# A change to a kernel

A Trainium2 kernel in raw Bass. Each change is traced through the code before it is run; then its result is given, and at the end why.

## The inputs

From the reference program:

~~~python
kernel_name = 'mk_perceiver_d4_seqx_r4_8d9d63'
~~~

The reference program's inputs, by name, type and shape:

~~~text
x: float32 [16, 64, 256]
ctx_1024: float32 [16, 1601, 256]
mask_Bx1x1xS2_fk0: float32 [16, 1, 1, 1601]
mask_BxS2_ik0: int32 [16, 1601]
L0_xattn_Wq: float32 [256, 256]
L0_xattn_bq: float32 [256]
L0_xattn_Wk: float32 [256, 256]
L0_xattn_bk: float32 [256]
L0_xattn_Wv: float32 [256, 256]
L0_xattn_bv: float32 [256]
L0_xattn_Wo: float32 [256, 256]
L0_xattn_bo: float32 [256]
L0_attn_qkv_w: float32 [768, 256]
L0_attn_proj_w: float32 [256, 256]
L0_attn_proj_b: float32 [256]
L0_attn_slopes: float32 [16]
L0_ffn_gate_w: float32 [64, 256]
L0_ffn_gate_bias: float32 [64]
L0_ffn_Wg: float32 [64, 176, 256]
L0_ffn_Wu: float32 [64, 176, 256]
L0_ffn_Wd: float32 [64, 256, 176]
L0_ffn_Sg: float32 [352, 256]
L0_ffn_Su: float32 [352, 256]
L0_ffn_Sd: float32 [256, 352]
L1_xattn_Wq: float32 [256, 256]
L1_xattn_bq: float32 [256]
L1_xattn_Wk: float32 [256, 256]
L1_xattn_bk: float32 [256]
L1_xattn_Wv: float32 [256, 256]
L1_xattn_bv: float32 [256]
L1_xattn_Wo: float32 [256, 256]
L1_xattn_bo: float32 [256]
L1_attn_Wq: float32 [256, 1024]
L1_attn_Wk: float32 [256, 1024]
L1_attn_Wv: float32 [256, 1024]
L1_attn_Wo: float32 [1024, 256]
L1_ffn_fast_b: float32 [16, 16]
L1_ffn_w_fc: float32 [1024, 256]
L1_ffn_w_proj: float32 [256, 1024]
L1_ffn_u: float32 [1024, 16]
L1_ffn_v: float32 [16, 256]
L1_ffn_gate: float32 []
L2_xattn_Wq: float32 [256, 256]
L2_xattn_bq: float32 [256]
L2_xattn_Wk: float32 [256, 256]
L2_xattn_bk: float32 [256]
L2_xattn_Wv: float32 [256, 256]
L2_xattn_bv: float32 [256]
L2_xattn_Wh: float32 [256, 256]
L2_xattn_bh: float32 [256]
L2_attn_lower_bound: float32 [256]
L2_attn_W_in: float32 [256, 768]
L2_attn_b_in: float32 [768]
L2_attn_W_out: float32 [256, 256]
L2_attn_b_out: float32 [256]
L2_attn_gamma: float32 [256]
L2_attn_beta: float32 [256]
L2_ffn_router_w: float32 [256, 14]
L2_ffn_w1: float32 [14, 256, 512]
L2_ffn_b1: float32 [14, 512]
L2_ffn_w2: float32 [14, 512, 256]
L2_ffn_b2: float32 [14, 256]
L3_xattn_Wq: float32 [256, 256]
L3_xattn_bq: float32 [256]
L3_xattn_Wk: float32 [256, 256]
L3_xattn_bk: float32 [256]
L3_xattn_Wv: float32 [256, 256]
L3_xattn_bv: float32 [256]
L3_xattn_Wo: float32 [256, 256]
L3_xattn_bo: float32 [256]
L3_attn_Wq: float32 [256, 256]
L3_attn_bq: float32 [256]
L3_attn_Wk: float32 [256, 256]
L3_attn_bk: float32 [256]
L3_attn_Wv: float32 [256, 256]
L3_attn_bv: float32 [256]
L3_ffn_W1: float32 [1024, 256]
L3_ffn_b1: float32 [1024]
L3_ffn_W2: float32 [256, 1024]
L3_ffn_b2: float32 [256]
L3_ffn_scale: float32 []
~~~

## The kernel

This version passes the check below. Parts that the changes do not touch are left out, as marked.

~~~python
from contextlib import ExitStack, contextmanager
import numpy as np
import concourse.bass as bass
from concourse import mybir
F32 = mybir.dt.float32
I32 = mybir.dt.int32
F32R = mybir.dt.float32r
ALU = mybir.AluOpType
ACT = mybir.ActivationFunctionType
AX = mybir.AxisListType
P = 128
B, S, D = 16, 64, 256
TOK = B * S
TILES = TOK // P
KC = D // P
HALF = 512
# ... lines 17 to 24 left out
def stage(nc, names):
    sems = [nc.alloc_semaphore(f"{n}_{nc.next_id()}") for n in names.split()]
    with ExitStack() as mem:
        block = mem.enter_context(nc.Block())
        yield (block, *sems)
    nc.clear_and_free_semaphores(sems)
    nc.all_engine_barrier()
def spread(ap, shape):
    return ap.to_broadcast(list(shape))
class Net:
    def __init__(self, nc, dram, ctx):
        self.nc, self.dram = nc, dram
        self.ctx = ctx
        self.x = self.sb("x_tok", [P, TILES, D])
        self.xnT = self.sb("xnT", [P, KC, TOK])
        self.actT = self.sb("actT", [P, KC, TOK])
        self.ident = self.sb("ident", [P, P])
# ... lines 42 to 48 left out
        self.ps = [whole[i // 2][:, (i % 2) * 1024:(i % 2) * 1024 + 1024] for i in range(4)]
# ... lines 50 to 55 left out
    def sb(self, name, shape, dt=F32, ctx=None):
        return (ctx or self.ctx).enter_context(self.nc.sbuf_tensor(name, shape, dt))
    def bank(self, i):
        return self.ps[i // 2][:, (i % 2) * 512:(i % 2) * 512 + 512]
# ... lines 60 to 63 left out
        def _(sp):
            sp.dma_start(net.x[:], d["x"].rearrange("(t p) n -> p t n", p=P)).then_inc(loaded, 16)
            sp.dma_start(net.ident[:], d["ident"]).then_inc(loaded, 16)
            sp.dma_start(net.stack2[:], d["stack2"]).then_inc(loaded, 16)
            sp.dma_start(net.parity[:], d["parity"]).then_inc(loaded, 16)
            sp.dma_start(net.swap[:], d["swap16"]).then_inc(loaded, 16)
            sp.wait_ge(loaded, 80)
        @block.vector
        def _(dve):
            nc.vector.memset(net.eps[:], EPS).then_inc(eps_set, 1)
            nc.vector.memset(net.ones[:], 1.0).then_inc(eps_set, 1)
            dve.wait_ge(eps_set, 2)
def norm(net, tag, src, gamma=None, beta=None):
# ... lines 77 to 87 left out
            def _(sp):
                sp.dma_start(gb[:, 0:KC], d[gamma]).then_inc(cols, 16)
                sp.dma_start(gb[:, KC:2 * KC], d[beta]).then_inc(cols, 16)
# ... lines 91 to 118 left out
        def _(pe):
            for t in range(TILES):
                pe.wait_ge(xn_ready, t + 1)
                for c in range(KC):
                    last = nc.tensor.transpose(net.bank(t % 8)[:, c * P:(c + 1) * P],
                                               xn[:, t, c * P:(c + 1) * P], net.ident[:])
                last.then_inc(turned, 1)
def project(net, tag, w, bias, chunks=KC, extra=None, src=None, w_sb=None, out=None):
# ... lines 127 to 129 left out
        wsb = w_sb or net.sb(tag + "_w", [P, chunks, D], ctx=mem)
        brow = net.sb(tag + "_b", [1, D], ctx=mem)
        @block.sync
        def _(sp):
            if not w_sb:
                sp.dma_start(wsb[:], d[w].rearrange("(c p) n -> p c n", p=P)).then_inc(w_in, 16)
            if bias:
                sp.dma_start(brow[:], d[bias]).then_inc(w_in, 16)
            if out is not None:
                for t in range(TILES):
                    sp.wait_ge(added, t + 1)
                    sp.dma_start(out[t * P:(t + 1) * P, :], net.x[:, t, :]).then_inc(stored, 16)
                sp.wait_ge(stored, 16 * TILES)
# ... lines 143 to 157 left out
        def _(dve):
            for t in range(TILES):
                dve.wait_ge(made, t + 1)
                nc.vector.tensor_tensor(net.x[:, t, :], net.x[:, t, :], net.bank(t % 8)[:, 0:D],
                                        ALU.add).then_inc(added, 1)
# ... lines 163 to 172 left out
        def _(sp):
            sp.dma_start(w[:], d[wq].rearrange("(c p) n -> p c n", p=P)).then_inc(w_in, 16)
            sp.dma_start(col[:], d[bq]).then_inc(w_in, 16)
            if mask:
                sp.dma_start(m[:].bitcast(I32) if mask == "mask_int" else m[:], d[mask]).then_inc(m_in, 16)
                sp.wait_ge(m_high, 1)
                sp.wait_ge(m_low, 1)
                sp.dma_start(m_rows, m_parts[:].bitcast(F32)).then_inc(stored, 16)
                sp.wait_ge(stored, 16)
        @block.tensor
        def _(pe):
            pe.wait_ge(w_in, 32)
            for c in range(KC):
                for h in range(2):
                    for k in range(KC):
                        last = nc.tensor.matmul(net.bank(2 * c + h), w[:, k, c * P:(c + 1) * P],
                                                net.xnT[:, k, h * HALF:(h + 1) * HALF], start=(k == 0), stop=(k == KC - 1))
                last.then_inc(full, 1)
# ... lines 191 to 207 left out
        def _(act):
            if mask:
                act.wait_ge(m_full, 1)
                nc.scalar.activation(m_parts[:, 0], m[:], ACT.Copy).then_inc(m_high, 1)
            act.wait_ge(bias_scaled, 1)
            act.wait_ge(full, 2)
            nc.scalar.activation(qT[:, 1], net.ps[1], ACT.Identity, scale=0.25, bias=scaled[:, 0:1]).then_inc(q_ready, 1)
def cross_attention(net, tag, wk, bk, wv, bv, qT, m_rows):
# ... lines 216 to 218 left out
    WINDOW = 48
    GROUPS = [(0, 4), (4, 7), (7, 10), (10, 13)]
# ... lines 221 to 229 left out
    with ExitStack() as mem, stage(nc, names) as (
# ... lines 231 to 234 left out
        wh = net.sb(tag + "_wh", [P, 2, KC, D], F32R, ctx=mem)
        wl = net.sb(tag + "_wl", [P, 2, KC, D], F32R, ctx=mem)
# ... lines 237 to 263 left out
        def inside(b):
            return 0 <= b < B
# ... lines 266 to 270 left out
        def after(eng, sem, n, most):
            n = upto(n, most)
            if n > 0:
                eng.wait_ge(sem, n)
# ... lines 275 to 293 left out
        def _(sp):
# ... lines 295 to 298 left out
            def load_masks(b, u):
                rows = m_rows[bass.ds(b, 1)].rearrange("o r n -> r (o n)")
# ... lines 301 to 321 left out
        def _(pool):
            def split_low(b, u, k):
                pool.wait_ge(high_done, 2 * b + k + 1)
                nc.gpsimd.tensor_tensor(cl[:, u, k, 0:CTX], staged(b, k), ch[:, u, k, 0:CTX], ALU.subtract).then_inc(low_done, 1)
# ... lines 326 to 337 left out
        def _(pe):
# ... lines 339 to 380 left out
            def maxima(b, u, c, g, into):
# ... lines 382 to 391 left out
                for j in range(4):
                    r = slice(32 * j, 32 * j + 32)
                    last = nc.tensor.matmul(into[j][:, 0:hi - lo], qb[r, u, c], kT[r, c, lo:hi], start=not masked, stop=True,
                                            skip_group_check=masked)
# ... lines 396 to 415 left out
            def attend(u, c, e, bank):
                for t in range(KEY_TILES):
                    w = P if t < KEY_TILES - 1 else LAST_KEYS
                    for j in range(4):
                        at = (4 * c + j) * WINDOW + 16 * e
# ... lines 421 to 425 left out
            def cycle(b, u, c, g):
                k = CYCLES * b + 4 * c + g
                half = 2 * b + c
                mine, other = sets[g % 2], sets[1 - g % 2]
                if inside(b):
# ... lines 431 to 434 left out
                if inside(mb):
                    wait_free(*before(b, c, g))
                    maxima(mb, mu, mc, mg, other)
                pb, pu = (b, u) if c else (b - 1, 1 - u)
                first = 0
                if g == 0 and inside(pb):
                    pe.wait_ge(exp_done, 4 * k + 1 if inside(b) else 4 * B * CYCLES)
                    if c == 1:
                        pe.wait_ge(v_taken, VALUES * pb + VALUES)
                    attend(pu, 1 - c, 0, mine[0])
                    first = 1
                if inside(b + 1):
# ... lines 447 to 452 stand in the diff
                    pe.wait_ge(z_ready, half + 2)
                    nc.tensor.transpose(mine[3][:, 0:P], z[:].rearrange("p j r -> p (j r)").bitcast(F32),
                                        net.ident[:]).then_inc(z_turned, 1)
                if g == 1 and c == 0 and inside(b - 1):
                    if inside(b):
                        pe.wait_ge(exp_done, 4 * k + 4)
                    pe.wait_ge(o_taken, 4 * half)
                    nc.tensor.matmul(mine[3][:, 0:KC * S], net.swap[:], den[:].rearrange("p c s -> p (c s)"), start=True,
                                     stop=True).then_inc(den_full, 1)
                piece = value_piece(b, u, c, g)
                if piece and inside(piece[0]):
# ... lines 464 to 471 stand in the diff
                        cycle(b, u, c, g)
            pe.wait_ge(w_low, 1)
            pe.wait_ge(pad_set, 2)
            pe.wait_ge(shift_set, 2 + masked)
            pe.wait_ge(sums_set, 2)
            each_batch(one)
        @block.vector
        def _(dve):
            def take_max(b, u, c, g, src, cycle_no):
# ... lines 481 to 486 left out
                half = 2 * b + c
                dve.wait_ge(max_done, unit + 1)
                nc.vector.tensor_reduce(negmax[:], pm[:, c], AX.X, ALU.max, negate=True).then_inc(z_step, 1)
                dve.wait_ge(z_step, 2 * half + 1)
                nc.vector.tensor_copy(z[:, :, 2], negmax[:]).then_inc(z_step, 1)
                dve.wait_ge(z_step, 2 * half + 2)
                nc.vector.tensor_tensor(z[:, :, 3], negmax[:], z[:, :, 2], ALU.subtract).then_inc(z_ready, 1)
            def take_output(half, c, bank, divided):
                dve.wait_ge(pv_full, half + 1)
                after(dve, out_ready, divided, B)
                for e in range(2):
# ... lines 498 to 502 left out
                    else:
                        dve.wait_ge(o_taken, 4 * half + 2)
                        nc.vector.scalar_tensor_tensor(num[:, c], src, own, num[:, c], ALU.mult, ALU.add).then_inc(o_taken, 1)
                        nc.vector.scalar_tensor_tensor(den[:, c], src, rest, den[:, c], ALU.mult, ALU.add).then_inc(o_taken, 1)
# ... lines 507 to 516 left out
            def divide(b, bank):
# ... lines 518 to 521 left out
                nc.vector.tensor_tensor(net.actT[:, 0:KC, bass.ds(b * S, S)], num[:], rec[:], ALU.mult).then_inc(out_ready, 1)
# ... lines 523 to 526 left out
            def one(b, u):
                for c in range(KC):
                    for g in range(4):
                        k = CYCLES * b + 4 * c + g
                        half = 2 * b + c
                        mine = sets[g % 2]
                        mb, mu, mc, mg = max_unit(b, u, c, g)
                        if inside(mb):
                            take_max(mb, mu, mc, mg, net.quads[1 - g % 2], k)
                        pb = b if c else b - 1
                        if g == 1 and c == 0 and inside(b - 1):
# ... lines 538 to 547 stand in the diff
            nc.vector.memset(z[:].bitcast(F32), 0.0).then_inc(shift_set, 1)
            if masked:
                dve.wait_ge(shift_set, 2)
                nc.vector.memset(z[:, :, 0:2].bitcast(F32), 1.0).then_inc(shift_set, 1)
            nc.vector.memset(ch[:, :, :, CTX:EVEN].bitcast(F32), 0.0).then_inc(pad_set, 1)
            nc.vector.memset(cl[:, :, :, CTX:EVEN].bitcast(F32), 0.0).then_inc(pad_set, 1)
            dve.wait_ge(w_high, 1)
            nc.vector.tensor_tensor(wl[:], raw_w, wh[:], ALU.subtract).then_inc(w_low, 1)
# ... lines 556 to 559 left out
            dve.wait_ge(out_ready, B)
        @block.scalar
        def _(act):
            def one(b, u):
                for c in range(KC):
                    for g in range(4):
                        k = CYCLES * b + 4 * c + g
                        half = 2 * b + c
                        mine = sets[g % 2]
                        lo, hi = GROUPS[g]
                        if inside(b):
                            act.wait_ge(s_full, k + 1)
                            for j in range(4):
                                nc.scalar.activation(probabilities(c, j, lo, hi).rearrange("p t q -> p (t q)"),
                                                     mine[j][:, 0:(hi - lo) * P], ACT.Exp).then_inc(exp_done, 1)
# ... lines 575 to 579 left out
                        if g == 3 and inside(b + c):
                            act.wait_ge(z_turned, half + 2)
                            nc.scalar.activation(nm[:, 1 - c], mine[3][:, 0:P], ACT.Copy).then_inc(nm_ready, 1)
                        if g == 2 and inside(b + 2):
                            split_high(b + 2, u, c)
            def split_high(b, u, k):
                act.wait_ge(raw_in[k], 16 * b + 16)
                nc.scalar.activation(ch[:, u, k, 0:CTX], staged(b, k), ACT.Copy).then_inc(high_done, 1)
            act.wait_ge(w_in, 32)
            nc.scalar.activation(wh[:], raw_w, ACT.Copy).then_inc(w_high, 1)
# ... lines 590 to 600 left out
def rotary(net, tag, chunks, wts, outs):
    nc, d = net.nc, net.dram
    UNITS = [(t, c, h) for t in range(2) for c in range(chunks) for h in range(2)]
    with ExitStack() as mem, stage(nc, "wq_in wk_in tab_in full taken rotated") as (
            block, wq_in, wk_in, tab_in, full, taken, rotated):
        w = net.sb(tag + "_w", [P, 4, KC, chunks * P], ctx=mem)
        tabs = net.sb(tag + "_rope", [P, 2, S], ctx=mem)
        part = net.sb(tag + "_part", [P, 2, 2, HALF], ctx=mem)
        @block.sync
        def _(sp):
            for n in range(4):
                sp.dma_start(w[:, n], d[wts[n]].rearrange("(c p) n -> p c n", p=P)).then_inc((wq_in, wk_in)[n // 2], 16)
            sp.dma_start(tabs[:], d[tag + "_rope"]).then_inc(tab_in, 16)
# ... lines 614 to 626 left out
        def _(dve):
            dve.wait_ge(tab_in, 16)
            for n, (t, c, h) in enumerate(UNITS):
# ... lines 630 to 632 left out
                for r in range(2):
                    nc.vector.tensor_tensor(part[:, n % 2, r].rearrange("p (b s) -> p b s", s=S),
                                            net.bank(2 * (n % 4) + r).rearrange("p (b s) -> p b s", s=S),
                                            spread(tabs[:, r:r + 1], (P, B // 2, S)), ALU.mult).then_inc(taken, 1)
        @block.gpsimd
        def _(pool):
            for n, (t, c, h) in enumerate(UNITS):
                pool.wait_ge(taken, 2 * n + 2)
                nc.gpsimd.tensor_tensor(outs[t][:, c, h * HALF:(h + 1) * HALF], part[:, n % 2, 0], part[:, n % 2, 1],
                                        ALU.add).then_inc(rotated, 1)
def attend_batches(net, tag, width, chunks, wv, extra_bias, qT, kT):
# ... lines 644 to 648 left out
    with ExitStack() as mem, stage(nc, names) as (
# ... lines 650 to 670 left out
        def inside(b):
            return not isinstance(b, int) or 0 <= b < B
# ... lines 673 to 680 left out
        def _(sp):
            sp.dma_start(w[:], d[wv].rearrange("(c p) n -> p c n", p=P)).then_inc(w_in, 16)
            sp.dma_start(dist[:], d[tag + "_dist"]).then_inc(tab_in, 16)
            if extra_bias == "alibi":
                for e in range(2):
                    sp.dma_start(slopes[e * S:(e + 1) * S, :], spread(d["slopes"][e:e + 1], (S, PAIRS))).then_inc(tab_in, 16)
# ... lines 687 to 698 left out
        def _(pe):
# ... lines 700 to 724 left out
            def step(b, u):
# ... lines 726 to 740 left out
                for hp in range(PAIRS):
                    r = S * (hp % 2)
                    at = (hp % 2) * 512 + (hp // 2) * width
# ... lines 744 to 803 left out
        def _(act):
            def queries(b, u):
                act.wait_ge(s_full, b + 1)
                for e in range(2):
                    at = 2 * (width // P) + e
# ... lines 809 to 842 left out
        w = net.sb(tag + "_w", [P, 3, KC, D], ctx=mem)
# ... lines 844 to 854 left out
        def _(sp):
            for n, name in enumerate(("L3_attn_Wq", "L3_attn_Wk", "L3_attn_Wv")):
                sp.dma_start(w[:, n], d[name].rearrange("(c p) n -> p c n", p=P)).then_inc(w_in, 16)
            sp.dma_start(cols[:, 0], d["L3_attn_bq"]).then_inc(w_in, 16)
            sp.dma_start(cols[:, 1], d["L3_attn_bk"]).then_inc(w_in, 16)
            sp.dma_start(bvb[:], spread(d["L3_attn_bv"], (P, D))).then_inc(w_in, 16)
            sp.dma_start(mask[:], d["causal"]).then_inc(w_in, 16)
        @block.gpsimd
        def _(pool):
            with pool.Fori(0, TILES) as t:
                pool.wait_ge(v_full, t + 1)
                nc.gpsimd.tensor_copy(xb[:], net.xnT[:, :, bass.ds(t * P, P)]).then_inc(xb_ready, 1)
# ... lines 867 to 924 left out
def rank_below(nc, dve, link, gt, eq, vals, tri, rank, n):
    shape = (P, TILES * n * n)
# ... lines 927 to 936 left out
def route_groups(net, tag, rwT):
    nc, d = net.nc, net.dram
    E, G, K = 64, 8, 8
    with ExitStack() as mem, stage(nc, "w_in logits sig chain rw_ready turned ones_set") as (
# ... lines 941 to 955 left out
        def _(sp):
            sp.dma_start(w[:], d["gate_wT"].rearrange("(c p) n -> p c n", p=P)).then_inc(w_in, 16)
            sp.dma_start(gb[:], spread(d["gate_bias"], (P, E))).then_inc(w_in, 16)
            sp.dma_start(tri[:], spread(d["tri8"].unsqueeze(0), (P, G, G))).then_inc(w_in, 16)
        @block.tensor
        def _(pe):
# ... lines 962 to 971 left out
            last.then_inc(turned, 1)
        @block.scalar
        def _(act):
            act.wait_ge(logits, 1)
            nc.scalar.activation(score[:].rearrange("p t e -> p (t e)"), net.bank(0), ACT.Sigmoid).then_inc(sig, 1)
        @block.vector
        def _(dve):
# ... lines 979 to 983 left out
            nc.vector.memset(rwT[:], 0.0).then_inc(ones_set, 1)
            dve.wait_ge(ones_set, 1)
            nc.vector.memset(rwT[E:E + 1, :], 1.0).then_inc(ones_set, 1)
# ... lines 987 to 1013 left out
            dve.wait_ge(turned, 1)
            for h in range(2):
                nc.vector.tensor_copy(rwT[0:E, h * HALF:(h + 1) * HALF], net.bank(1 + h)[0:E, :]).then_inc(ones_set, 1)
            dve.wait_ge(ones_set, 4)
def route_top1(net, tag, rwT):
    nc, d = net.nc, net.dram
    E = 14
    with ExitStack() as mem, stage(nc, "w_in logits ex shifted chain rw_ready turned out_ready") as (
# ... lines 1022 to 1031 left out
        def _(sp):
            sp.dma_start(w[:], d["router_w"].rearrange("(c p) n -> p c n", p=P)).then_inc(w_in, 16)
            sp.dma_start(tri[:], spread(d["tri14"].unsqueeze(0), (P, E, E))).then_inc(w_in, 16)
        @block.tensor
        def _(pe):
# ... lines 1037 to 1046 left out
            last.then_inc(turned, 1)
        @block.scalar
        def _(act):
            act.wait_ge(shifted, 1)
            nc.scalar.activation(pr[:], pr[:], ACT.Exp).then_inc(ex, 1)
        @block.vector
        def _(dve):
# ... lines 1054 to 1058 left out
            link(nc.vector.memset(rwT[:], 0.0))
# ... lines 1060 to 1063 left out
            nc.vector.tensor_tensor(pr[:], lg[:], spread(tot[:].unsqueeze(2), (P, TILES, E)),
                                    ALU.subtract).then_inc(shifted, 1)
            rank_below(nc, dve, link, gt[:], eq[:], lg, tri[:], rank[:].rearrange("p t g -> p (t g)"), E)
            link(nc.vector.tensor_scalar(rank[:], rank[:], 0.5, None, ALU.is_lt))
            dve.wait_ge(ex, 1)
            link(nc.vector.tensor_reduce(tot[:], pr[:], AX.X, ALU.add))
            link(nc.vector.reciprocal(tot[:], tot[:]))
            link(nc.vector.tensor_tensor(pr[:], pr[:], rank[:], ALU.mult))
            nc.vector.tensor_tensor(pr[:], pr[:], spread(tot[:].unsqueeze(2), (P, TILES, E)),
                                    ALU.mult).then_inc(rw_ready, 1)
            dve.wait_ge(turned, 1)
# ... lines 1075 to 1080 stand in the diff
    UNITS = 4
    WIDTH = d[packed].shape[2]
    o_u = 2 * P if gated else 0
    o_d = o_u + 2 * P
    o_s = o_d + D
    names = ("w_in0 w_in1 b2_in x_hi x_lo w_hi w_lo ring_full act_done up_done h_ready h_hi h_lo down_done out_ready "
             "turned added")
    with ExitStack() as mem, stage(nc, names) as (
            block, w_in0, w_in1, b2_in, x_hi, x_lo, w_hi, w_lo, ring_full, act_done, up_done, h_ready, h_hi, h_lo,
            down_done, out_ready, turned, added):
        w_in = (w_in0, w_in1)
        w = net.sb(tag + "_w", [P, 2, WIDTH], ctx=mem)
        wh = net.sb(tag + "_wh", [P, 2, o_s + P], F32R, ctx=mem)
        wl = net.sb(tag + "_wl", [P, 2, o_s], F32R, ctx=mem)
        xh = net.sb(tag + "_xh", [P, KC, TOK], F32R, ctx=mem)
        xl = net.sb(tag + "_xl", [P, KC, TOK], F32R, ctx=mem)
# ... lines 1097 to 1099 left out
        g = net.sb(tag + "_g", [P, 2, HALF], ctx=mem)
        gu = net.sb(tag + "_gu", [P, 2, HALF], ctx=mem)
        h = net.sb(tag + "_h", [P, 2, HALF], ctx=mem)
        hh = net.sb(tag + "_hh", [P, 2, HALF], F32R, ctx=mem)
        hl = net.sb(tag + "_hl", [P, 2, HALF], F32R, ctx=mem)
        out_sb = net.sb(tag + "_out", [P, KC, TOK], ctx=mem)
        ring = [net.bank(j) for j in range(4)]
        acc = [[net.bank(4 + 2 * c + half) for half in range(2)] for c in range(KC)]
# ... lines 1108 to 1113 left out
        def _(sp):
            for u in range(2):
                sp.dma_start(w[:, u], d[packed][u]).then_inc(w_in[u], 16)
            sp.dma_start(b2s[0:rows, :], d[b2]).then_inc(b2_in, 16)
            with sp.Fori(0, tiles // 2 - 1) as i:
                for u in range(2):
                    tile = 2 * i + u
                    sp.wait_ge(w_lo, tile + 1)
                    sp.wait_ge(act_done, 2 * tile + 4)
                    sp.dma_start(w[:, u], d[packed][bass.ds(tile + 2, 1)].rearrange("o p n -> p (o n)")).then_inc(w_in[u], 16)
        @block.tensor
        def _(pe):
            def split_product(out, u, at, right, start, stop):
                for n, (a, b) in enumerate(((wh, 0), (wl, 0), (wh, 1))):
                    last = nc.tensor.matmul(out, a[:, u, at:at + P], right[b], start=start and n == 0,
                                            stop=stop and n == 2, skip_group_check=not start and not stop)
                return last
            def down(i, n):
                u, half = n // 2 % 2, n % 2
                pe.wait_ge(h_lo, UNITS * i + n + 3)
                for c in range(KC):
                    last = split_product(acc[c][half], u, o_d + c * P, (hh[:, n % 2], hl[:, n % 2]), False, False)
                last.then_inc(down_done, 1)
            def one(i, first, last_pair):
                for n in range(UNITS):
                    u, half = n // 2, n % 2
                    if half == 0:
                        pe.wait_ge(w_lo, 2 * i + u + 1)
                    tok = slice(half * HALF, (half + 1) * HALF)
                    for j in range(KINDS):
                        q = KINDS * n + j
                        unit = UNITS * i + n
                        if not gated:
                            pe.wait_ge((act_done, h_ready)[j], unit + 1)
                        elif j == 0:
                            pe.wait_ge(h_ready, unit + 1)
                        else:
                            pe.wait_ge((act_done, up_done)[j - 1], unit + 2)
# ... lines 1152 to 1169 left out
            pe.wait_ge(x_lo, 2)
            pairs(pe, one)
            pe.wait_ge(out_ready, 4)
            for t in range(TILES):
# ... lines 1174 to 1176 left out
                if t % 4 == 3:
                    last.then_inc(turned, 1)
        @block.vector
        def _(dve):
            for sem in (act_done, up_done, h_ready, h_lo, down_done):
                dve.sem_inc(sem, 2)
            def split_low(tile, u):
                dve.wait_ge(w_hi, tile + 1)
                nc.vector.tensor_tensor(wl[:, u], w[:, u, 0:o_s], wh[:, u, 0:o_s], ALU.subtract).then_inc(w_lo, 1)
            def one(i, first, last_pair):
                for n in range(UNITS):
                    unit = UNITS * i + n
                    src = g
                    dve.wait_ge(act_done, unit + 3)
                    if gated:
                        q = KINDS * n + 1
                        dve.wait_ge(ring_full, UNITS * KINDS * i + q + 1)
                        nc.vector.tensor_tensor(gu[:, n % 2], g[:, n % 2], ring[q % 4], ALU.mult).then_inc(up_done, 1)
                        dve.wait_ge(up_done, unit + 3)
                        src = gu
                    q = KINDS * n + KINDS - 1
                    dve.wait_ge(ring_full, UNITS * KINDS * i + q + 1)
                    nc.vector.tensor_tensor(h[:, n % 2], src[:, n % 2], ring[q % 4], ALU.mult).then_inc(h_ready, 1)
                    dve.wait_ge(h_hi, unit + 1)
                    nc.vector.tensor_tensor(hl[:, n % 2], h[:, n % 2], hh[:, n % 2], ALU.subtract).then_inc(h_lo, 1)
                    if n % 2 == 0 and not (last_pair and n == 2):
                        split_low(2 * i + n // 2 + 1, 1 - n // 2)
            dve.wait_ge(x_hi, 2)
            nc.vector.tensor_tensor(xl[:], net.xnT[:], xh[:], ALU.subtract).then_inc(x_lo, 1)
            nc.vector.tensor_tensor(rl[:], rwT[:], rh[:], ALU.subtract).then_inc(x_lo, 1)
            split_low(0, 0)
            pairs(dve, one)
            dve.wait_ge(down_done, 2 + 2 * tiles)
            nc.vector.tensor_copy(out_sb[:, 1, 0:HALF], acc[1][0]).then_inc(out_ready, 1)
            nc.vector.tensor_copy(out_sb[:, 1, HALF:TOK], acc[1][1]).then_inc(out_ready, 1)
            for part in range(2):
                dve.wait_ge(turned, part + 1)
                nc.vector.tensor_tensor(net.x[:, 4 * part:4 * part + 4, :], net.x[:, 4 * part:4 * part + 4, :],
                                        net.ps[part][:].rearrange("p (t f) -> p t f", f=D), ALU.add).then_inc(added, 1)
            dve.wait_ge(added, 2)
        @block.scalar
        def _(act):
            def split_high(tile, u, wait):
                act.wait_ge(w_in[u], wait)
                nc.scalar.activation(wh[:, u], w[:, u, 0:o_s + P], ACT.Copy).then_inc(w_hi, 1)
# ... lines 1222 to 1259 left out
        def _(sp):
            sp.dma_start(w[:], d[name].rearrange("(t p) n -> p t n", p=P)).then_inc(w_in, 16)
# ... lines 1262 to 1294 left out
        def _(act):
            for c in range(cols // P):
                for h in range(0, tiles, 4):
                    n = c * -(-tiles // 4) + h // 4
                    z = min(h + 4, tiles)
                    act.wait_ge(turned, n + 1)
                    nc.scalar.activation(out[:, c, h * P:z * P], net.bank(n % 8)[:, 0:(z - h) * P], ACT.Copy).then_inc(taken, 1)
def bit_hidden(net, tag, wfcT):
    nc, d = net.nc, net.dram
    R = 16
    with ExitStack() as mem, stage(nc, "w_in low low_taken made relu_done squared") as (
# ... lines 1306 to 1314 left out
        def _(sp):
            sp.dma_start(vT[:], d["L1_ffn_vT"].rearrange("(c p) n -> p c n", p=P)).then_inc(w_in, 16)
            sp.dma_start(fbT[:], d["L1_ffn_fbT"]).then_inc(w_in, 16)
            sp.dma_start(uT[:], d["L1_ffn_uT"]).then_inc(w_in, 16)
            sp.dma_start(gate[:], spread(d["L1_ffn_gate"], (R, 1))).then_inc(w_in, 16)
        @block.tensor
        def _(pe):
# ... lines 1322 to 1332 left out
            def product(c, tok, bank):
# ... lines 1334 to 1338 left out
        def _(act):
            for n in range(16):
                act.wait_ge(made, n + 1)
                if n >= 2:
                    act.wait_ge(squared, n - 1)
                nc.scalar.activation(r[:, n % 2], net.bank(n % 8), ACT.Relu).then_inc(relu_done, 1)
# ... lines 1345 to 1358 left out
def scan_mixer(net, tag, y):
    nc, d = net.nc, net.dram
    names = "w_in made taken chain pchain u_ready p_ready out_ready turned y_taken"
    with ExitStack() as mem, stage(nc, names) as (
            block, w_in, made, taken, chain, pchain, u_ready, p_ready, out_ready, turned, y_taken):
        w = net.sb(tag + "_w", [P, KC, 6 * P], ctx=mem)
# ... lines 1365 to 1374 left out
        def at(buf, n):
# ... lines 1376 to 1379 left out
        def _(sp):
            sp.dma_start(w[:], d["L2_attn_W_in"].rearrange("(c p) n -> p c n", p=P)).then_inc(w_in, 16)
            sp.dma_start(bcols[:], d["L2_attn_b_in"]).then_inc(w_in, 16)
            sp.dma_start(lb[:], d["L2_attn_lb"]).then_inc(w_in, 16)
        @block.tensor
        def _(pe):
            pe.wait_ge(w_in, 48)
            for n in range(12):
                if n >= 8:
                    pe.wait_ge(taken, n - 7)
                c, tok = n // 2, slice((n % 2) * HALF, (n % 2 + 1) * HALF)
# ... lines 1391 to 1401 left out
        def _(act):
            act.wait_ge(w_in, 48)
            for n in range(12):
                c, tok = n // 2, slice((n % 2) * HALF, (n % 2 + 1) * HALF)
# ... lines 1406 to 1412 left out
        def _(dve):
# ... lines 1414 to 1444 left out
            for e in range(2):
                nc.vector.tensor_tensor(oml[:, e], u[:, 0, e], u[:, 1, e], ALU.add).then_inc(out_ready, 1)
        @block.gpsimd
        def _(pool):
# ... lines 1449 to 1451 left out
            with pool.Fori(0, B - 1) as i:
                n = B - 2 - i
                nc.gpsimd.tensor_tensor(tmp[:, 1], lam_at(n), at(rev, n + 1), ALU.mult).then_inc(pchain, 1)
                pool.wait_ge(pchain, 2 * i + 2)
                nc.gpsimd.tensor_tensor(at(rev, n), tmp[:, 1], at(u, n), ALU.add).then_inc(pchain, 1)
                pool.wait_ge(pchain, 2 * i + 3)
            pool.sem_inc(p_ready, 1)
def lora_hidden(net, tag, gm, e2):
# ... lines 1460 to 1462 left out
    with ExitStack() as mem, stage(nc, names) as (
            block, w_in, chain, picked, ev_made, ev_taken, e_ready, c_made, c_taken, made, taken, g_made, g_taken):
        w = net.sb(tag + "_w", [P, KC, 1024], ctx=mem)
# ... lines 1466 to 1475 left out
        def _(sp):
            sp.dma_start(w[:], d["L3_ffn_W1T"].rearrange("(c p) n -> p c n", p=P)).then_inc(w_in, 16)
            sp.dma_start(b1[:], d["L3_ffn_b1"]).then_inc(w_in, 16)
            sp.dma_start(scale[:], spread(d["L3_ffn_scale"], (R, 1))).then_inc(w_in, 16)
            sp.dma_start(own[:], d["own_batch"]).then_inc(w_in, 16)
            sp.dma_start(m4[:], d["m4"]).then_inc(w_in, 16)
        @block.tensor
        def _(pe):
# ... lines 1484 to 1496 left out
            def product(c, tok, bank):
# ... lines 1498 to 1503 left out
            for n in range(8):
                r, tok = n // 2, slice((n % 2) * HALF, (n % 2 + 1) * HALF)
# ... lines 1506 to 1510 left out
        def _(act):
            act.wait_ge(w_in, 80)
            for n in range(16):
                act.wait_ge(made, n + 1)
                nc.scalar.activation(net.actT[:, n // 2, (n % 2) * HALF:(n % 2 + 1) * HALF], net.bank(n % 8), ACT.Gelu,
                                     bias=b1[:, n // 2:n // 2 + 1]).then_inc(taken, 1)
        @block.vector
        def _(dve):
# ... lines 1519 to 1531 left out
            for h in range(2):
                dve.wait_ge(c_made, h + 1)
                tok = slice(h * HALF, (h + 1) * HALF)
                nc.vector.scalar_tensor_tensor(c1[:, tok], net.bank(2 + h)[0:R, :], scale[:, 0:1], own[:, tok], ALU.mult,
                                               ALU.mult).then_inc(c_taken, 1)
            for n in range(8):
                r, tok = n // 2, slice((n % 2) * HALF, (n % 2 + 1) * HALF)
# ... lines 1539 to 1541 left out
def heads_reshaped(net, tag, scratch):
    nc, d = net.nc, net.dram
    names = "turned taken stored loaded turned_back taken_back"
    with ExitStack() as mem, stage(nc, names) as (block, turned, taken, stored, loaded, turned_back, taken_back):
# ... lines 1546 to 1548 left out
        def _(sp):
            for t in range(TILES):
                sp.wait_ge(taken, t + 1)
                for e in range(2):
                    sp.dma_start(scratch[2 * t + e].rearrange("h s f -> s h f"),
                                 a[e * S:(e + 1) * S, t, :].rearrange("p (h f) -> p h f", f=16)).then_inc(stored, 16)
            sp.wait_ge(stored, 32 * TILES)
            flat = scratch.rearrange("b h s f -> (b h s f)").rearrange("(t p n) -> p t n", p=P, n=D)
            sp.dma_start(r[:], flat).then_inc(loaded, 16)
        @block.tensor
        def _(pe):
            for t in range(TILES):
# ... lines 1561 to 1563 left out
                last.then_inc(turned, 1)
            pe.wait_ge(loaded, 16)
            pe.wait_ge(taken, TILES)
            for t in range(TILES):
                for c in range(KC):
                    last = nc.tensor.transpose(net.bank(t)[:, c * P:(c + 1) * P], r[:, t, c * P:(c + 1) * P], net.ident[:])
                last.then_inc(turned_back, 1)
        @block.scalar
        def _(act):
            for t in range(TILES):
                act.wait_ge(turned, t + 1)
                nc.scalar.activation(a[:, t, :], net.bank(t)[:, 0:D], ACT.Copy).then_inc(taken, 1)
            for t in range(TILES):
                act.wait_ge(turned_back, t + 1)
                nc.scalar.activation(net.actT[:, 0:KC, t * P:(t + 1) * P],
                                     net.bank(t)[:, 0:D].rearrange("p (c n) -> p c n", c=KC), ACT.Copy).then_inc(taken_back, 1)
def program(nc, dram, out, only=None):
# ... lines 1581 to 1586 stand in the diff
            pre = f"L{layer}_xattn_"
            norm(net, f"nx{layer}", net.x)
            with net.nc.sbuf_tensor(f"qT{layer}", [P, KC, TOK], F32) as qT:
                queries(net, f"q{layer}", pre + "Wq", pre + "bq", mask, qT, m_rows)
                cross_attention(net, f"x{layer}", pre + "Wk", pre + "bk", pre + "Wv", pre + "bv", qT,
                                m_rows if mask else None)
            if scratch is not None:
                heads_reshaped(net, f"xr{layer}", scratch)
            project(net, f"px{layer}", pre + wo, pre + bo)
        xattn(0, "Wo", "bo")
        norm(net, "na0", net.x)
        self_attention(net, "a0", 32, 2, ["L0_q", "L0_qr", "L0_k", "L0_kr", "L0_v"], "alibi")
        project(net, "pa0", "L0_proj", "L0_proj_b")
        norm(net, "nf0", net.x)
# ... lines 1601 to 1607 stand in the diff
            self_attention(net, "a1", 128, 8, ["L1_q", "L1_qr", "L1_k", "L1_kr", "L1_v"], "band")
            project(net, "pa1", "L1_attn_Wo", None, chunks=8)
        norm(net, "nf1", net.x)
        with net.eight_chunks("act_f1"), ExitStack() as mem:
            wfcT = net.sb("wfcT", [P, KC, 1024], ctx=mem)
            wprT = net.sb("wprT", [P, 8, D], ctx=mem)
# ... lines 1614 to 1619 left out
        with net.eight_chunks("act_mix"), ExitStack() as mem:
# ... lines 1621 to 1623 left out
        project(net, "pa2", "L2_attn_W_out", "L2_attn_b_out", src=net.xnT)
        norm(net, "nf2", net.x)
        with ExitStack() as mem:
            rwT = net.sb("rw2", [P, TOK], ctx=mem)
            route_top1(net, "r2", rwT)
            experts(net, "e2", "L2_pack", L2_TILES, P, rwT, "L2_ffn_b2", False)
        xattn(3, "Wo", "bo", "mask_int")
        norm(net, "na3", net.x)
        causal_attention(net, "a3")
        norm(net, "nf3", net.x)
        with net.eight_chunks("act_f3"), ExitStack() as mem:
            gm = net.sb("gm", [64, 4, TOK], ctx=mem)
            e2 = net.sb("e2f", [64, 4, D], ctx=mem)
# ... lines 1637 to 1644 stand in the diff
def _rope(head_dim, sections):
    inv = (1.0 / 10000.0 ** (np.arange(0, head_dim, 2, dtype=np.float32) / np.float32(head_dim))).astype(np.float32)
    ang = np.arange(S, dtype=np.float32)[:, None] * inv[None, :]
    j = np.arange(P) % head_dim
    f = ang.T[j % (head_dim // 2)]
    sign = np.where(j < head_dim // 2, -1.0, 1.0).astype(np.float32)[:, None]
    return np.stack([np.cos(f), np.sin(f) * sign], 1).astype(np.float32)
def _rotated(w, head_dim):
    shape = w.shape
    w = w.reshape(shape[0], -1, 2, head_dim // 2)
    return np.ascontiguousarray(w[:, :, ::-1, :].reshape(shape))
def arrange(a):
    f = np.float32
    o = {"x": np.ascontiguousarray(a["x"].reshape(TOK, D))}
    T = lambda m: np.ascontiguousarray(m.T)
    row = lambda v: np.ascontiguousarray(v.reshape(1, -1))
# ... lines 1661 to 1692 left out
    o["gate_wT"], o["gate_bias"] = T(a["L0_ffn_gate_w"]), row(a["L0_ffn_gate_bias"])
    o["tri8"] = np.tril(np.ones((8, 8), f), -1)
    o["tri14"] = np.tril(np.ones((14, 14), f), -1)
    def pack(tiles, ups, down, expert_of, experts, b1):
        rows = tiles * P
        parts = []
        for m in ups:
            m = np.concatenate([m, np.zeros((rows - m.shape[0], D), f)])
            parts.append(m.reshape(tiles, P, KC, P).transpose(0, 3, 2, 1).reshape(tiles, P, KC * P))
        down = np.concatenate([down, np.zeros((rows - down.shape[0], D), f)])
        parts.append(down.reshape(tiles, P, D))
        sel = np.zeros((tiles, P, P), f)
        for r, e in enumerate(expert_of):
            sel[r // P, e, r % P] = 1.0
        parts.append(sel)
# ... lines 1708 to 1718 stand in the diff
    o["L2_ffn_b2"] = np.concatenate([a["L2_ffn_b2"], np.zeros((P - 14, D), f)])
    o["router_w"] = np.ascontiguousarray(a["L2_ffn_router_w"])
    o["L1_ffn_w_fc"], o["L1_ffn_w_proj"] = (np.ascontiguousarray(a["L1_ffn_" + n]) for n in ("w_fc", "w_proj"))
    o["L1_ffn_vT"], o["L1_ffn_fbT"], o["L1_ffn_uT"] = T(a["L1_ffn_v"]), T(a["L1_ffn_fast_b"]), T(a["L1_ffn_u"])
    o["L1_ffn_gate"] = a["L1_ffn_gate"].reshape(1, 1)
    split = lambda m: m.reshape(*m.shape[:-1], -1, P, 2)
    o["L2_attn_W_in"] = np.ascontiguousarray(np.moveaxis(split(a["L2_attn_W_in"]), -1, -2).reshape(D, 6 * P))
    o["L2_attn_b_in"] = np.ascontiguousarray(np.moveaxis(split(a["L2_attn_b_in"]), -1, -2).reshape(6, P).T)
    for n, k in (("lower_bound", "lb"), ("gamma", "gamma"), ("beta", "beta")):
        o["L2_attn_" + k] = np.ascontiguousarray(a["L2_attn_" + n].reshape(P, 2))
    o["L2_attn_W_out"] = np.ascontiguousarray(a["L2_attn_W_out"].reshape(P, 2, D).transpose(1, 0, 2).reshape(D, D))
    o["L2_attn_b_out"] = row(a["L2_attn_b_out"])
    for w in ("Wq", "Wk", "Wv"):
        o["L3_attn_" + w] = T(a["L3_attn_" + w])
# ... lines 1733 to 1743 left out
def kernel(**inputs):
# ... lines 1745 to 1747 left out
    arrays, dram = {}, {}
    for name, v in arrange({k: np.asarray(v) for k, v in inputs.items()}).items():
        arrays["in_" + name] = v
        dram[name] = nc.dram_tensor("in_" + name, v.shape, mybir.dt.from_np(v.dtype), kind="ExternalInput").ap()
# ... lines 1752 to 1755 left out
~~~

## The check

Each version is built for the chip and then run in the instruction-level simulator with its race detector on. The run must end, and the outputs must be finite and agree with the reference within bounds. A version can fail by a data race, a semaphore race, a deadlock, NaN or inf, wrong values, a read of memory that it has not written, or a refusal by the build. The simulator fills memory that was never written with NaN and refuses most reads of bytes that still belong to an earlier tile.

## Change 1, to the kernel above

~~~diff
--- before.py
+++ after.py
@@ -447,6 +447,8 @@
                     if inside(b):
                         pe.wait_ge(exp_done, 4 * k + 1 + first)
                     project_k(b + 1, 1 - u, c, g, mine[first])
+                if first:
+                    attend(pu, 1 - c, 1, mine[0])
                 if g == 3 and inside(b + c):
                     if inside(b):
                         pe.wait_ge(exp_done, 4 * k + 4)
@@ -464,8 +466,6 @@
                     if inside(b):
                         pe.wait_ge(exp_done, 4 * k + 2 + first)
                     project_v(*piece[1:], mine[1 + first])
-                if first:
-                    attend(pu, 1 - c, 1, mine[0])
             def one(b, u):
                 for c in range(KC):
                     for g in range(4):
@@ -538,10 +538,10 @@
                             divide(b - 1, mine[3])
                         piece = value_piece(b, u, c, g)
                         present = piece and inside(piece[0])
+                        if g == 0 and inside(pb):
+                            take_output(half - 1, 1 - c, mine[0], pb)
                         if present:
                             take_v(*piece, mine[2 if g == 0 and inside(pb) else 1])
-                        if g == 0 and inside(pb):
-                            take_output(half - 1, 1 - c, mine[0], pb)
                         if g == 0 and c == 0 and inside(b - 1) and inside(b + 1):
                             take_q(b + 1, 1 - u)
             nc.vector.tensor_copy(ones_r[:], net.ones[:]).then_inc(shift_set, 1)
@@ -1075,6 +1075,155 @@
             for h in range(2):
                 nc.vector.tensor_copy(rwT[0:E, h * HALF:(h + 1) * HALF], net.bank(1 + h)[0:E, :]).then_inc(out_ready, 1)
             dve.wait_ge(out_ready, 2)
+def gated_experts(net, tag, packed, rwT, rw_rows):
+    nc, d = net.nc, net.dram
+    UNITS = 2 * GATED_TILES
+    GROUPS = 8
+    o_u, o_d = 2 * P, 4 * P
+    WIDTH = o_d + D
+    names = ("w_in0 w_in1 x_hi x_lo w_hi w_lo gate_full up_full act_done up_done h_ready h_hi h_lo down_done out_ready0 out_ready1 "
+             "turned added rw_stored0 rw_stored1 " + " ".join(f"rw_in{g}" for g in range(GROUPS)))
+    with ExitStack() as mem, stage(nc, names) as (
+            block, w_in0, w_in1, x_hi, x_lo, w_hi, w_lo, gate_full, up_full, act_done, up_done, h_ready, h_hi, h_lo,
+            down_done, out_ready0, out_ready1, turned, added, rw_stored0, rw_stored1, *rw_in):
+        w_in, out_ready = (w_in0, w_in1), (out_ready0, out_ready1)
+        w = net.sb(tag + "_w", [P, 2, WIDTH], ctx=mem)
+        wh = net.sb(tag + "_wh", [P, 2, WIDTH], F32R, ctx=mem)
+        wl = net.sb(tag + "_wl", [P, 2, WIDTH], F32R, ctx=mem)
+        xh = net.sb(tag + "_xh", [P, KC, TOK], F32R, ctx=mem)
+        xl = net.sb(tag + "_xl", [P, KC, TOK], F32R, ctx=mem)
+        rw = net.sb(tag + "_rw", [P, GROUPS, TOK], ctx=mem)
+        g = net.sb(tag + "_g", [P, 2, HALF], ctx=mem)
+        gu = net.sb(tag + "_gu", [P, 2, HALF], ctx=mem)
+        h = net.sb(tag + "_h", [P, 2, HALF], ctx=mem)
+        hh = net.sb(tag + "_hh", [P, 2, HALF], F32R, ctx=mem)
+        hl = net.sb(tag + "_hl", [P, 2, HALF], F32R, ctx=mem)
+        out_sb = net.sb(tag + "_out", [P, KC, TOK], ctx=mem)
+        gates, ups = [net.bank(0), net.bank(2)], [net.bank(1), net.bank(3)]
+        acc = [[net.bank(4 + 2 * c + half) for half in range(2)] for c in range(KC)]
+        def group(n):
+            tile = n // 2 - SHARED_TILES
+            return tile // 11 if tile >= 0 else None
+        def hidden_by(n):
+            return (up_done, n + 1) if group(n) is None else (h_ready, n + 1 - 2 * SHARED_TILES)
+        def after(eng, sem, n):
+            if n > 0:
+                eng.wait_ge(sem, n)
+        @block.sync
+        def _(sp):
+            for tile in range(2):
+                sp.dma_start(w[:, tile], d[packed][tile]).then_inc(w_in[tile], 16)
+            for k in range(GROUPS):
+                rows = slice(8 * k, 8 * k + 8)
+                sp.dma_start(rw_rows[rows], spread(rwT[rows].unsqueeze(1), (8, 16, TOK))).then_inc(
+                    rw_stored1 if k else rw_stored0, 16)
+            for k in range(GROUPS):
+                sp.wait_ge(rw_stored1 if k else rw_stored0, 16 * (GROUPS - 1) if k else 16)
+                sp.dma_start(rw[:, k], rw_rows[8 * k:8 * k + 8].rearrange("e r n -> (e r) n")).then_inc(rw_in[k], 16)
+                if k < 2:
+                    sp.wait_ge(w_lo, k + 1)
+                    sp.dma_start(w[:, k], d[packed][k + 2]).then_inc(w_in[k], 16)
+            for tile in range(4, GATED_TILES):
+                u = tile % 2
+                sp.wait_ge(w_lo, tile - 1)
+                sp.dma_start(w[:, u], d[packed][tile]).then_inc(w_in[u], 16)
+        @block.tensor
+        def _(pe):
+            def split_product(out, u, at, right, start, stop):
+                for m, (a, b) in enumerate(((wh, 0), (wl, 0), (wh, 1))):
+                    last = nc.tensor.matmul(out, a[:, u, at:at + P], right[b], start=start and m == 0,
+                                            stop=stop and m == 2, skip_group_check=not start and not stop)
+                return last
+            def down(n):
+                u, half = n // 2 % 2, n % 2
+                pe.wait_ge(h_lo, n + 1)
+                for c in range(KC):
+                    last = split_product(acc[c][half], u, o_d + c * P, (hh[:, n % 2], hl[:, n % 2]), n < 2, n >= UNITS - 2)
+                last.then_inc(down_done, 1)
+            for n in range(UNITS):
+                u, half = n // 2 % 2, n % 2
+                tok = slice(half * HALF, (half + 1) * HALF)
+                if half == 0:
+                    pe.wait_ge(w_lo, n // 2 + 1)
+                if n < 2:
+                    pe.wait_ge(x_lo, n + 1)
+                after(pe, act_done, n - 1)
+                for k in range(KC):
+                    last = split_product(gates[n % 2], u, k * P, (xh[:, k, tok], xl[:, k, tok]), k == 0, k == KC - 1)
+                last.then_inc(gate_full, 1)
+                after(pe, up_done, n - 1)
+                for k in range(KC):
+                    last = split_product(ups[n % 2], u, o_u + k * P, (xh[:, k, tok], xl[:, k, tok]), k == 0, k == KC - 1)
+                last.then_inc(up_full, 1)
+                if n:
+                    down(n - 1)
+            down(UNITS - 1)
+            for half in range(2):
+                pe.wait_ge(out_ready[half], 2)
+                for t in range(4 * half, 4 * half + 4):
+                    for c in range(KC):
+                        last = nc.tensor.transpose(net.ps[half][:, (t % 4) * D + c * P:(t % 4) * D + (c + 1) * P],
+                                                   out_sb[:, c, t * P:(t + 1) * P], net.ident[:])
+                last.then_inc(turned, 1)
+        @block.vector
+        def _(dve):
+            def split_low(tile):
+                u = tile % 2
+                dve.wait_ge(w_hi, tile + 1)
+                nc.vector.tensor_tensor(wl[:, u], w[:, u], wh[:, u], ALU.subtract).then_inc(w_lo, 1)
+            split_low(0)
+            for half in range(2):
+                tok = slice(half * HALF, (half + 1) * HALF)
+                dve.wait_ge(x_hi, half + 1)
+                nc.vector.tensor_tensor(xl[:, :, tok], net.xnT[:, :, tok], xh[:, :, tok], ALU.subtract).then_inc(x_lo, 1)
+            for n in range(UNITS):
+                half = n % 2
+                k = group(n)
+                dve.wait_ge(act_done, n + 1)
+                dve.wait_ge(up_full, n + 1)
+                product = h if k is None else gu
+                nc.vector.tensor_tensor(product[:, n % 2], g[:, n % 2], ups[n % 2], ALU.mult).then_inc(up_done, 1)
+                dve.wait_ge(up_done, n + 1)
+                if k is not None:
+                    if k != group(n - 1):
+                        dve.wait_ge(rw_in[k], 16)
+                    nc.vector.tensor_tensor(h[:, n % 2], gu[:, n % 2], rw[:, k, half * HALF:(half + 1) * HALF],
+                                            ALU.mult).then_inc(h_ready, 1)
+                dve.wait_ge(h_hi, n + 1)
+                nc.vector.tensor_tensor(hl[:, n % 2], h[:, n % 2], hh[:, n % 2], ALU.subtract).then_inc(h_lo, 1)
+                if half == 0 and n // 2 + 1 < GATED_TILES:
+                    split_low(n // 2 + 1)
+            for half in range(2):
+                dve.wait_ge(down_done, UNITS - 1 + half)
+                nc.vector.tensor_copy(out_sb[:, 1, half * HALF:(half + 1) * HALF], acc[1][half]).then_inc(out_ready[half], 1)
+            for part in range(2):
+                dve.wait_ge(turned, part + 1)
+                nc.vector.tensor_tensor(net.x[:, 4 * part:4 * part + 4, :], net.x[:, 4 * part:4 * part + 4, :],
+                                        net.ps[part][:].rearrange("p (t f) -> p t f", f=D), ALU.add).then_inc(added, 1)
+            dve.wait_ge(added, 2)
+        @block.scalar
+        def _(act):
+            def split_high(tile):
+                u = tile % 2
+                act.wait_ge(w_in[u], 16 * (tile // 2 + 1))
+                nc.scalar.activation(wh[:, u], w[:, u], ACT.Copy).then_inc(w_hi, 1)
+            for half in range(2):
+                tok = slice(half * HALF, (half + 1) * HALF)
+                nc.scalar.activation(xh[:, :, tok], net.xnT[:, :, tok], ACT.Copy).then_inc(x_hi, 1)
+            split_high(0)
+            for n in range(UNITS):
+                act.wait_ge(gate_full, n + 1)
+                after(act, up_done, n - 1)
+                nc.scalar.activation(g[:, n % 2], gates[n % 2], ACT.Silu).then_inc(act_done, 1)
+                act.wait_ge(*hidden_by(n))
+                after(act, down_done, n - 1)
+                nc.scalar.activation(hh[:, n % 2], h[:, n % 2], ACT.Copy).then_inc(h_hi, 1)
+                if n % 2 == 0 and n // 2 + 1 < GATED_TILES:
+                    after(act, down_done, n)
+                    split_high(n // 2 + 1)
+            for half in range(2):
+                act.wait_ge(down_done, UNITS - 1 + half)
+                nc.scalar.activation(out_sb[:, 0, half * HALF:(half + 1) * HALF], acc[0][half], ACT.Copy).then_inc(out_ready[half], 1)
 def experts(net, tag, packed, tiles, rows, rwT, b2, gated):
     nc, d = net.nc, net.dram
     KINDS = 3 if gated else 2
@@ -1581,6 +1730,7 @@
     with ExitStack() as ctx:
         net = Net(nc, dram, ctx)
         scratch = nc.dram_tensor("heads_scratch", (B, HEADS, S, 16), F32, kind="Internal").ap()
+        rw_rows = nc.dram_tensor("routed_rows", (64, 16, TOK), F32, kind="Internal").ap()
         m_rows = nc.dram_tensor("mask_rows", (B, 2, CTX), F32, kind="Internal").ap()
         load_all(net)
         def xattn(layer, wo, bo, mask=None, scratch=None):
@@ -1601,7 +1751,7 @@
         with ExitStack() as mem:
             rwT = net.sb("rw0", [P, TOK], ctx=mem)
             route_groups(net, "r0", rwT)
-            experts(net, "e0", "L0_pack", L0_TILES, P, rwT, "L0_b2", True)
+            gated_experts(net, "e0", "L0_pack", rwT, rw_rows)
         xattn(1, "Wo", "bo", "mask_f32")
         norm(net, "na1", net.x)
         with net.eight_chunks("act_a1"):
@@ -1637,8 +1787,8 @@
             lora_hidden(net, "lh", gm, e2)
             project(net, "pf3", "L3_ffn_W2T", "L3_ffn_b2", chunks=8, out=out,
                     extra=lambda t: [(gm[:, r, t * P:(t + 1) * P], e2[:, r, :]) for r in range(4)])
-L0_ROWS = 64 * 176 + 352
-L0_TILES = 2 * -(-L0_ROWS // (2 * P))
+SHARED_TILES = -(-352 // P)
+GATED_TILES = SHARED_TILES + 64 * 176 // P
 L2_TILES = 14 * 4
 def _columns(v, chunks):
     return np.ascontiguousarray(v.reshape(chunks, P).T)
@@ -1708,11 +1858,15 @@
         if b1 is not None:
             parts.append(b1.reshape(tiles, P, 1))
         return np.ascontiguousarray(np.concatenate(parts, 2))
-    Wg = np.concatenate([a["L0_ffn_Wg"].reshape(-1, D), a["L0_ffn_Sg"]])
-    Wu = np.concatenate([a["L0_ffn_Wu"].reshape(-1, D), a["L0_ffn_Su"]])
-    Wd = np.concatenate([a["L0_ffn_Wd"].transpose(0, 2, 1).reshape(-1, D), a["L0_ffn_Sd"].T])
-    o["L0_pack"] = pack(L0_TILES, [Wg, Wu], Wd, list(np.repeat(np.arange(64), 176)) + [64] * 352, 65, None)
-    o["L0_b2"] = np.zeros((P, D), f)
+    def hidden_rows(routed, shared):
+        routed = routed.reshape(8, 8, 11, 16, D).transpose(0, 2, 1, 3, 4).reshape(-1, D)
+        pad = np.zeros((SHARED_TILES * P - shared.shape[0], D), f)
+        return np.concatenate([shared, pad, routed]).reshape(GATED_TILES, P, D)
+    def by_columns(m):
+        return m.reshape(GATED_TILES, P, KC, P).transpose(0, 3, 2, 1).reshape(GATED_TILES, P, KC * P)
+    o["L0_pack"] = np.ascontiguousarray(np.concatenate(
+        [by_columns(hidden_rows(a["L0_ffn_Wg"], a["L0_ffn_Sg"])), by_columns(hidden_rows(a["L0_ffn_Wu"], a["L0_ffn_Su"])),
+         hidden_rows(a["L0_ffn_Wd"].transpose(0, 2, 1), a["L0_ffn_Sd"].T)], 2))
     w1 = a["L2_ffn_w1"].transpose(0, 2, 1).reshape(-1, D)
     o["L2_pack"] = pack(L2_TILES, [w1], a["L2_ffn_w2"].reshape(-1, D), list(np.repeat(np.arange(14), 512)), 14,
                         a["L2_ffn_b1"].reshape(-1))
~~~

### Trace

1. Hunks in order.
 - PE `cycle`: `attend(pu, 1 - c, 1, mine[0])` moves from after `project_v` to just after `project_k`. Banks `mine[0]`, `mine[1]`, `mine[2]` at g = 0.
 - DVE `one`: `take_output` now precedes `take_v`. Semaphores `pv_full`, `o_taken`, `v_taken`.
 - New `gated_experts`: 28 semaphores, 12 SBUF tensors, all eight banks.
 - `program`: DRAM `routed_rows` (64, 16, TOK), and the call is changed.
 - Constants: `SHARED_TILES` = 3, `GATED_TILES` = 3 + 88 = 91.
 - `arrange`: `L0_pack` becomes [91, 128, 768], and `L0_b2` is gone.

2. Attention, PE side. At g = 0 with `first` = 1 the order was attend e=0 (`mine[0]`), `project_k` (`mine[1]`), `project_v` (`mine[2]`), attend e=1 (`mine[0]`). Does the early attend lose a wait? Bank `mine[0]` was freed by `exp_done, 4 * k + 1` before e=0. For c = 1, `v_taken, VALUES * pb + VALUES` also stands before e=0 and covers all values of the batch. The removed place carried no wait of its own; `project_v` keeps `exp_done, 4 * k + 2 + first`. The e=1 call needs nothing that `project_v` of this cycle provides.

3. Attention, DVE side. `take_output` waits `pv_full, half + 1`, met by the attend that now comes before `project_v`. Can they block each other? Up to attend e=1, PE waits in this cycle on no `v_taken` increment of the same cycle's piece, because `project_v` already stood after attend e=0 and its wait. So there is no cycle. `take_v` now comes after `take_output`, and so after the attend whose `pv_full` that waits for.

4. Does any later wait on `o_taken` stand for "take_v has read `mine[2]`"? In the next cycle PE calls `wait_free(*before(b, c, g))` and writes maxima into that set. The body of `wait_free` and the value-piece schedule are left out, so this stays open; no printed line shows a failure.

5. Unpacking: 20 named semaphores (w_in0 through rw_stored1) plus `*rw_in` with 8. `names` gives the same 20, then 8. Matches.

6. Layout. `reshape(8, 8, 11, 16, D).transpose(0, 2, 1, 3, 4)` gives group, tile, expert, row, so a tile's partition is 16·e + r. `rw_rows[8k:8k+8]` viewed as "(e r) n" gives the same partition order. `group(n)`: n = 6 is tile 3, so 0; n = 27 is tile 13, so 0; n = 28 gives 11 // 11 = 1; n = 181 gives 87 // 11 = 7. Columns: gate 256, up 256, down 256 = 768 = `o_d + D`. `by_columns` puts the feature on partitions and the hidden row on columns, as lhsT needs. The shared part is 352 rows plus 32 zero rows; a zero up product gives zero. Shared units skip the routing weight, formerly the row of ones. The values agree.

7. Routing DMAs. The source `rwT[rows].unsqueeze(1)` spread to (8, 16, TOK) has step 0 in a non-leading dim, and a source may repeat. The destination names each element once. Load 0 waits `rw_stored0` 16; loads 1 to 7 wait `rw_stored1` 112 = 7·16, the total, so partial increments cannot satisfy it. The Trainium skill's DMA page requires exactly such a completion wait for a DMA that reads another's output. Each `rw_in[k]` has one DMA, waited at the first unit of its group.

8. Weight ring. Tile 0 brings `w_in0` to 16. Tile 2 is issued after `w_lo` 1, hence after ACT passed `w_in0` ≥ 16 and both splits read slot 0. Tile 3 follows `w_lo` 2; tile 4 follows `w_lo` 3. ACT waits 16·(tile//2 + 1): tile 90 waits 736, and slot 0 gets 46 loads = 736. Could SP hang on `w_lo` 2? It needs DVE n = 0 only, a shared unit that uses no `rw`.

9. `wh` reuse: at even n ACT waits `down_done` n, i.e. `down(n - 1)`, the last reader of tile n/2 − 1, whose slot tile n/2 + 1 takes. DVE writes `wl` after `w_hi`, so it is ordered after the same wait. Last trip: n = 180 gives 91 < 91 false, so no extra split.

10. Gate/up banks: PE n waits `act_done` n − 1 and `up_done` n − 1, the readers of n − 2. Gates use banks 0, 2; ups use 1, 3; ACT and DVE read different banks of one pair. Middle trip n = 90: act_done 89 frees bank 0.

11. SBUF pairs. `g` is rewritten after `up_done` n − 1. `hh` is rewritten after `down_done` n − 1, i.e. down(n − 2). `hl` write at n follows `h_hi` n + 1, which follows that wait. Does DVE's write of `h` at n pass its own read at n − 2? DVE first waits `up_full` n + 1; PE reached it only after down(n − 2) waited `h_lo` n − 1. Closed. `gu` is covered since `h_hi` n − 1 needs its `h_ready`. At the switch n = 6, `hidden_by` gives `h_ready` 1, the first increment. For n < 6 `up_done` n + 1 marks `h` itself.

12. Cycle check on even n: DVE waits `w_hi`; ACT waits `down_done` n; PE must do gate(n), up(n), down(n − 1). Those need `w_lo` n/2 + 1 (given at n − 2), act_done n − 1, up_done n − 1, h_lo n (DVE n − 1). All are already granted. No cycle.

13. Accumulators: banks 4 to 7, one group each. start at m = 0 for n = 0 and 1, stop at n = 180 and 181. The PSUM page's bank-wide clearing by the first matmul harms nothing, since each bank holds one group. Half 0 is read after `down_done` 181 from banks 4 and 6 while down(181) writes 5 and 7. Half 1 waits 182.

14. Tail: `out_ready[half]` gets one increment from DVE and one from ACT, and 2 needs both. Transposes for half 0 go to banks 0 and 1, long read by then; half 1 to banks 2 and 3 while DVE adds from 0 and 1. The fill (t % 4)·256 + 128·c stays under 1024.

15. Start: PE waits `x_lo` n + 1 for its half; `x_lo` follows `x_hi`. Space: 18432 + 16384 + 32768 + 20480 + 8192 = 96256 bytes beside 4096 for `rwT` and about 25 KiB of shown persistent tensors, far below 208 KiB. DVE takes at most one PSUM input, and no Pool work touches PSUM.

16. Names: `L0_b2` and `L0_TILES` had their only printed uses removed.

17. Weighing: no fault follows from the printed lines. The riskiest new access is the rewrite of `wh[:, u]`, closed by `after(act, down_done, n)`. The open point is the unseen `wait_free` against the reordered `take_v`. The forecast is a pass.

Verdict before the run: it passes the check (chance of passing: 77 in 100).

### Result

The version passed the check. It also gave the right result on a Trainium2 chip.

## Why change 1 passed

A near version failed with a semaphore race:

~~~text
SemaphoreRace: DVE (I-18814) increments semaphore 114:out_ready_13196 from 2 to 3 and is not ordered after PE (I-17330)'s wait for it >= 2, which can be met by Activation (I-20184) (incremented it to 1) and also by this update: on hardware the wait may pass after either.
~~~

From that version to this one:

~~~diff
--- before.py
+++ after.py
@@ -1082,10 +1082,10 @@
     o_u, o_d = 2 * P, 4 * P
     WIDTH = o_d + D
-    names = ("w_in0 w_in1 x_hi x_lo w_hi w_lo gate_full up_full act_done up_done h_ready h_hi h_lo down_done out_ready "
+    names = ("w_in0 w_in1 x_hi x_lo w_hi w_lo gate_full up_full act_done up_done h_ready h_hi h_lo down_done out_ready0 out_ready1 "
              "turned added rw_stored0 rw_stored1 " + " ".join(f"rw_in{g}" for g in range(GROUPS)))
     with ExitStack() as mem, stage(nc, names) as (
             block, w_in0, w_in1, x_hi, x_lo, w_hi, w_lo, gate_full, up_full, act_done, up_done, h_ready, h_hi, h_lo,
-            down_done, out_ready, turned, added, rw_stored0, rw_stored1, *rw_in):
-        w_in = (w_in0, w_in1)
+            down_done, out_ready0, out_ready1, turned, added, rw_stored0, rw_stored1, *rw_in):
+        w_in, out_ready = (w_in0, w_in1), (out_ready0, out_ready1)
         w = net.sb(tag + "_w", [P, 2, WIDTH], ctx=mem)
         wh = net.sb(tag + "_wh", [P, 2, WIDTH], F32R, ctx=mem)
@@ -1160,5 +1160,5 @@
             down(UNITS - 1)
             for half in range(2):
-                pe.wait_ge(out_ready, 2 * half + 2)
+                pe.wait_ge(out_ready[half], 2)
                 for t in range(4 * half, 4 * half + 4):
                     for c in range(KC):
@@ -1196,5 +1196,5 @@
             for half in range(2):
                 dve.wait_ge(down_done, UNITS - 1 + half)
-                nc.vector.tensor_copy(out_sb[:, 1, half * HALF:(half + 1) * HALF], acc[1][half]).then_inc(out_ready, 1)
+                nc.vector.tensor_copy(out_sb[:, 1, half * HALF:(half + 1) * HALF], acc[1][half]).then_inc(out_ready[half], 1)
             for part in range(2):
                 dve.wait_ge(turned, part + 1)
@@ -1224,5 +1224,5 @@
             for half in range(2):
                 act.wait_ge(down_done, UNITS - 1 + half)
-                nc.scalar.activation(out_sb[:, 0, half * HALF:(half + 1) * HALF], acc[0][half], ACT.Copy).then_inc(out_ready, 1)
+                nc.scalar.activation(out_sb[:, 0, half * HALF:(half + 1) * HALF], acc[0][half], ACT.Copy).then_inc(out_ready[half], 1)
 def experts(net, tag, packed, tiles, rows, rwT, b2, gated):
     nc, d = net.nc, net.dram
~~~

The easiest place to break is the tail of `gated_experts`. For each half, DVE and ACT each copy part of `out_sb`, and PE may transpose only when both parts are there. The passing version gives each half its own semaphore. `out_ready[half]` gets exactly two increments, one from each engine, so `pe.wait_ge(out_ready[half], 2)` needs both.

The near version used one `out_ready` with `pe.wait_ge(out_ready, 2 * half + 2)`. ACT and DVE increment independently, four times in all, so a count of 2 does not say whose increments arrived. ACT's two alone would reach 2 while DVE's half 0 copy into `out_sb[:, 1, ...]` is unfinished, because nothing orders ACT's second increment after DVE's first.

The message reports that ambiguity: a DVE increment from 2 to 3 is not ordered after PE's wait for at least 2, and that wait could be met by this update as well as by Activation's. The wait is likely the half 0 one, since its threshold is 2. The rule behind the message is this: where the increments are equal, as here, an increment beyond the count that a wait asks for must be ordered after that wait or after the increments that the wait counts, or it can stand in for one that the wait needs. The code shows why this matters. Early reading of `out_sb` on a chip was not run for the near version.

The trace in hindsight. The forecast was right. Step 14 decided it: "`out_ready[half]` gets one increment from DVE and one from ACT, and 2 needs both". It did not say what a shared count would have allowed. Recounted and correct: 28 semaphores, 112 for `rw_stored1`, 46 loads giving 736, `down_done` 181 and 182, and 96256 bytes.

Step 4 left `wait_free` open. The simulator pass raises no fault against the reordered `take_output` and `take_v`; the chip run gave the right result but proves no order.

To carry over. Where two engines increment one semaphore for successive halves, check whether one engine's later increment can stand in for the other's missing one. A semaphore per half, waited at its full total, closes that.
